# A change to a kernel

A Trainium2 kernel in raw Bass. Each change is traced through the code before it is run; then its result is given, and at the end why.

## The inputs

From the reference program:

~~~python
kernel_name = 'mk_flamingo_gated_d4_seqx_r8_5d793d'
~~~

The reference program's inputs, by name, type and shape:

~~~text
x: float32 [4, 256, 256]
ctx_2048: float32 [4, 256, 256]
g_xattn: float32 [4]
g_ffn: float32 [4]
L0_ffn_router_weight: float32 [8, 256]
L0_ffn_sh_gate: float32 [1024, 256]
L0_ffn_sh_up: float32 [1024, 256]
L0_ffn_sh_down: float32 [256, 1024]
L0_ffn_r_gate: float32 [128, 256]
L0_ffn_r_up: float32 [128, 256]
L0_ffn_r_down: float32 [256, 128]
L1_xattn_Wi: float32 [768, 16]
L1_xattn_bi: float32 [16]
L1_xattn_Wf: float32 [768, 16]
L1_xattn_bf: float32 [16]
L1_xattn_ln_scale: float32 [256]
L1_ffn_gate_w: float32 [8, 256]
L1_ffn_gate_proj: float32 [8, 176, 256]
L1_ffn_up_proj: float32 [8, 176, 256]
L1_ffn_down_proj: float32 [8, 256, 176]
L2_ffn_gate_w: float32 [8, 256]
L2_ffn_w1: float32 [8, 128, 256]
L2_ffn_w2: float32 [8, 256, 128]
L2_ffn_w3: float32 [8, 128, 256]
L2_ffn_ws1: float32 [128, 256]
L2_ffn_ws2: float32 [256, 128]
L2_ffn_ws3: float32 [128, 256]
L3_ffn_weight: float32 [256, 256]
L3_ffn_bias: float32 [256]
~~~

## The kernel

This version passes the check below. Parts that the changes do not touch are left out, as marked.

~~~python
from contextlib import ExitStack
import numpy as np
import concourse.bass as bass
from concourse import mybir
F32 = mybir.dt.float32
F32R = mybir.dt.float32r
BF16 = mybir.dt.bfloat16
I32 = mybir.dt.int32
ALU = mybir.AluOpType
ACT = mybir.ActivationFunctionType
X = mybir.AxisListType.X
P = 128
B, S, C = 4, 256, 256
NT = B * S // P
TB = S // P
KC = C // P
H, DH = 16, 16
# ... lines 18 to 30 left out
C_ID = 0
# ... lines 32 to 75 left out
        at = B_SEL + SEL_FIRST[part] * P
        g[:3 * E, at:at + len(expert)] = p[:3 * E, None] % E == np.array(expert)[None, :]
    return f, g
class Signal:
# ... lines 80 to 83 left out
    def tick(self, *event):
        assert self.step > 1 or event not in self.seen, event
        self.count += self.step
        self.seen[event] = self.count
        self.known[event] = self.count
        return self.sem, self.step
    def at(self, *event):
        if self.known.get("checked") and event not in self.known:
            print("UNKNOWN", self.sem, event)
        return self.sem, self.known.get(event, 1)
    def last(self):
        return self.sem, self.count
def flamingo(nc, known, x_in, ctx_in, ctxT_in, k01_in, k3_in, wff_in, wr_in, wg_in, gb_in, g_in, lns_in,
             w3_in, b3_in, cf_in, cb_in, out, layers=8):
    with ExitStack() as stack:
# ... lines 99 to 102 left out
        ps = stack.enter_context(nc.psum_tensor("ps", [P, 8, 512], F32))
        x = sb("x", [P, NT, C])
        xn = sb("xn", [P, B, TB, C])
        xrep = sb("xrep", [P, TB, H, 4, DH])
        ctx = sb("ctx", [P, NT, C])
        ctxT = sb("ctxT", [P, KC, B * S])
        vaug = sb("vaug", [P, 2, TB, H, HV])
# ... lines 110 to 117 left out
        mT = sb("mT", [P, 2, C], BF16)
        nm = sb("nm", [P, 2, 2, 2 * H])
        oT = sb("oT", [P, 2, C])
        small = sb("small", [P, 992])
        nat = sb("nat", [P, TB, H, 17])
# ... lines 123 to 125 left out
        ohr = sb("ohr", [P, B * H], F32R)
        ohb = sb("ohb", [P, H], BF16)
# ... lines 128 to 135 left out
        mv = sb("mv", [P, NT, 2])
        ve = sb("ve", [P, NT])
        rstd = sb("rstd", [P, NT])
        twT = sb("twT", [P, B * S], BF16)
# ... lines 140 to 142 left out
        qbd = arena[:].rearrange("p (u h s) -> p u h s", u=2, h=H)
# ... lines 144 to 149 left out
        ident = cf[:, C_ID:C_ID + P]
# ... lines 151 to 165 left out
        xb = xrep[:].rearrange("p t h r d -> p (t h r d)").bitcast(BF16)
        xqn = xb[:, 0:1024].rearrange("p (u t c) -> p u t c", u=2, t=TB)
        xqT = xb[:, 1024:2048].rearrange("p (u k s) -> p u k s", u=2, k=KC)
        wqy, wqm = (xrep[:].rearrange("p t h r d -> p (t h r d)")[:, n * 512:(n + 1) * 512] for n in range(2))
        w3q = xb[:, 2048:2560].rearrange("p (o c) -> p o c", o=2)
        w3T = xb[:, 2560:3072].rearrange("p (k o) -> p k o", k=KC)
        ws3 = xrep[:].rearrange("p t h r d -> p (t h r d)")[:, 1536:1792]
        def role(name):
            at = C_ROLE + ROLES.index(name)
            return cf[:, at:at + 1]
        sx = [signal(f"x_loaded{b}", 16) for b in range(B)]
        s_cf, s_cb, s_ctx, s_ctxT, s_small, s_b3 = (signal(n, 16) for n in (
            "cf_loaded", "cb_loaded", "ctx_loaded", "ctxT_loaded", "small_loaded", "late_loaded"))
        s_kraw = [signal(f"keys_loaded{u}", 16) for u in range(2)]
# ... lines 180 to 186 stand in the diff
        s = type("Signals", (), {n: signal(n) for n in names})
        def scaled_block(part, f):
            return (0 if f == 8 else None, f, f - 1 if f else None)[part]
        bank_of = {}
        for part in range(3):
            n, turned = 0, False
# ... lines 193 to 200 left out
        def bc(ap, *shape):
            return ap.broadcast_to([P, *shape])
        @block.sync
        def _(sp):
# ... lines 205 to 210 left out
            def load_weights(w):
                if w >= RR:
                    sp.wait_ge(*s.w_lo.at(w - RR))
                sp.dma_start(raww[:, w % RR, :], wff_in[w]).then_inc(*s_wraw[w % RR].tick(w))
            sp.dma_start(x[:, 0:TB, :], x_in[:, 0:TB, :]).then_inc(*sx[0].tick())
            sp.dma_start(cf[:, 0:C_FIRST], cf_in[:, 0:C_FIRST]).then_inc(*s_cf.tick("first"))
# ... lines 217 to 234 left out
            for w in range(RR, {1: 6, 2: 15, 3: 15, 4: 23, 5: 26}.get(layers, WBLOCKS)):
                load_weights(w)
                if w == 12:
                    sp.wait_ge(*s.x_done.at(2, B - 1))
# ... lines 239 to 244 left out
            for b in range(B):
                sp.wait_ge(*s.x_done.at(layers - 1, b))
                sp.dma_start(out[:, b * TB:(b + 1) * TB, :], x[:, b * TB:(b + 1) * TB, :]).then_inc(*s_out.tick(b))
            sp.wait_ge(*s_out.last())
        @block.tensor
        def _(pe):
            bank_read = {}
            def free(bank):
# ... lines 253 to 259 stand in the diff
                        pair = 2 * g + q
                        src = xrep[:, t, 2 * pair:2 * pair + 2, :, :].rearrange("p h r d -> p (h r d)")
                        mm = pe.transpose(ps[:, bank, q * C + t * P:q * C + (t + 1) * P], src, ident)
                mm.then_inc(*s.pe_q.tick(l, b, g))
# ... lines 264 to 274 stand in the diff
                    for t in range(TB):
                        free(t)
                        for o in range(2):
                            h = 2 * pair + o
                            pe.matmul(ps[:, t, o * S:(o + 1) * S], qbd[:, b % 2, h, t * P:(t + 1) * P],
                                      kst[:, b, pair * S:(pair + 1) * S], start=o == 0, stop=False,
                                      skip_group_check=True)
                        pe.matmul(ps[:, t, :].rearrange("p (o k) -> p o k", o=2)[:, :, t * P:(t + 1) * P], identb,
                                  maskn.unsqueeze(1).broadcast_to([P, 2, P]), start=False, stop=True,
                                  skip_group_check=True).then_inc(*s.pe_a.tick(0, b, pair, t))
                        bank_read[t] = s.rowmax.at(0, b, pair, t)
                def max_rows(b):
                    pe.wait_ge(*s.nm_done.at(0, b))
                    free(0)
                    for t in range(TB):
                        mm = pe.transpose(ps[0:32, 0, t * P:(t + 1) * P], nm[:, b % 2, t, :], ident)
                    mm.then_inc(*s.pe_m.tick(0, b))
                    bank_read[0] = s.m_st.at(0, b)
                def scores_T(b, pair):
                    bank = 2 + 2 * (pair % 2)
                    pe.wait_ge(*s.m_st.at(0, b))
                    free(bank)
                    for kt in range(TB):
# ... lines 298 to 300 left out
                        pe.matmul(whole, kst[:, b, pair * S + kt * P:pair * S + (kt + 1) * P],
                                  qbd[:, b % 2, 2 * pair:2 * pair + 2, q0:S], start=True, stop=False,
                                  skip_group_check=True)
                        for o in range(2):
                            h = 2 * pair + o
                            pe.matmul(whole[:, o, :], ohb[:, h:h + 1].broadcast_to([P, P]), mT[:, b % 2, q0:S],
                                      start=False, stop=False, skip_group_check=True)
                        mm = pe.matmul(whole[:, :, 0:P], identb, maskt.unsqueeze(1).broadcast_to([P, 2, P]),
                                       start=False, stop=True, skip_group_check=True)
                    mm.then_inc(*s.pe_b.tick(0, b, pair))
                    bank_read[bank] = s.p_done.at(0, b, pair)
                def values(b, pair):
                    pe.wait_ge(*s.p_done.at(0, b, pair))
                    if pair % 2 == 0:
                        free(6)
# ... lines 316 to 325 left out
                    bank_read[6] = s.o_sb.at(0, b, pair // 2)
# ... lines 327 to 335 left out
                for b in range(B):
                    pe.wait_ge(*s.vaug_done.at(0, b))
                    if b + 1 < B:
                        pe.wait_ge(*s.k_st.at(0, b + 1))
                    for pair in range(PAIRS + 1):
# ... lines 341 to 344 left out
                        elif b + 1 < B:
# ... lines 346 to 353 left out
            def tokens_T(l, b, bank):
                pe.wait_ge(*s.xn_done.at(l, b))
                free(bank)
                for k in range(KC):
                    for t in range(TB):
                        mm = pe.transpose(ps[:, bank, k * S + t * P:k * S + (t + 1) * P],
                                          xn[:, b, t, k * P:(k + 1) * P], ident)
# ... lines 361 to 366 stand in the diff
                    tokens_T(l, b, 4 + b)
                    bank_read[4 + b] = s.xT_lo.at(l, b)
                for t in range(NT):
                    if t % TB == 0:
                        pe.wait_ge(*s.xT_lo.at(l, t // TB))
# ... lines 372 to 377 left out
                mm.then_inc(*s.pe_lg.tick(part))
                def token_weights(i):
                    f, hh = divmod(i, 2)
                    e = scaled_block(part, f)
                    if e is not None:
# ... lines 383 to 386 left out
                        free(bank)
                        at = B_SEL + (SEL_FIRST[part] + e) * P
                        pe.matmul(ps[:, bank, :], cb[:, at:at + P], twT[:, hh * HALF:(hh + 1) * HALF],
                                  start=True, stop=True).then_inc(*s.pe_bc.tick(part, i))
                        bank_read[bank] = (s.bc_sb if part == 2 else s.h_done).at(part, i)
                def hidden(i):
                    f, hh = divmod(i, 2)
                    w = FFN_FIRST[part] + f
                    if hh == 0:
                        pe.wait_ge(*s.w_lo.at(w))
                    if part == 2:
                        token_weights(i)
                    for what, col, sig, reader in (("g", 0, s.pe_g, s.a1_done), ("u", 2 * P, s.pe_u, s.u_done)):
                        bank = bank_of[what, part, i]
                        free(bank)
# ... lines 402 to 408 left out
                        bank_read[bank] = reader.at(part, i)
                    if part < 2:
                        token_weights(i)
                def weights_T(part):
                    pe.wait_ge(*s.tw_done.at(part))
                    bank = bank_of["tw", part, None]
                    free(bank)
# ... lines 416 to 419 left out
                    bank_read[bank] = s.twT_done.at(part)
                    pe.wait_ge(*s.twT_done.at(part))
                twT_seen = {part: False}
                def down(i):
# ... lines 424 to 426 left out
                    if i == 0:
                        pe.wait_ge(*s.lg_read.at(part))
                    for tt in range(4):
                        t = 4 * hh + tt
                        n = 0
                        for ht, wt in ((hhi, whi), (hlo, whi), (hhi, wlo)):
                            mm = pe.matmul(ps[:, t // 2, (t % 2) * C:(t % 2 + 1) * C],
                                           ht[:, i % 3, tt * P:(tt + 1) * P], wt[:, w % WR, 4 * P:BLK],
# ... lines 435 to 444 left out
                for bank in range(4):
                    bank_read[bank] = s.x_done.at(l, bank)
            def attention1():
                for bank in (0, 1):
                    free(bank)
# ... lines 450 to 458 left out
                for b in range(B):
                    tokens_T(2, b, 4 + b)
                    bank_read[4 + b] = s.xT_hi.at(2, b)
                for b in range(B):
                    pe.wait_ge(*s.xT_hi.at(2, b))
# ... lines 464 to 467 left out
                for bank in (0, 1):
                    bank_read[bank] = s.gate_done.at("rows")
# ... lines 470 to 541 left out
                pe.transpose(ps[0:16, 7, 0:P], wmax, ident).then_inc(*s.pe_wmax.tick())
                for b in range(B):
                    pe.wait_ge(*s.vaug_done.at(2, b))
# ... lines 545 to 585 left out
            def attention3():
# ... lines 587 to 598 left out
                def queries(b, g, bank):
                    pe.wait_ge(*s.xn_done.at(6, b))
                    free(bank)
                    for o in range(2):
                        h = 2 * g + o
                        j = h % 4
                        mm = pe.matmul(ps[:, bank, o * S:(o + 1) * S], cf[:, C_REP + j * P:C_REP + (j + 1) * P],
                                       xn[:, b, h // 4, :], start=True, stop=True)
                    mm.then_inc(*s.pe_q.tick(6, b, g))
                    bank_read[bank] = s.q_st.at(6, b, g)
# ... lines 609 to 695 left out
            pe.wait_ge(*s_cf.last())
# ... lines 697 to 713 left out
        def _(act):
            copy, exp, tanh = ACT.Copy, ACT.Exp, ACT.Tanh
            def act_op(out_, in_, func, tick, **kw):
                return nc.scalar.activation(out_, in_, func, **kw).then_inc(*tick)
            def keys(l, b, names):
                act.wait_ge(*s_kraw[b % 2].at(b, l == 3))
                if l == 3 and b == 0:
                    act.wait_ge(*s.pe_a.at(2, B - 1, PAIRS - 1))
                act_op(kst[:, b, :], rawk[:, b % 2, :], copy, s.k_hi.tick(l, b), scale=role(names))
            def queries(l, b, g, bank, name):
                act.wait_ge(*s.pe_q.at(l, b, g))
                if g >= 2:
                    act.wait_ge(*s.q_st.at(l, b, g - 2))
                elif b:
                    act.wait_ge(*s.q_st.at(l, b - 1, 2 + g))
                act_op(qtmp[:, g % 2, :], ps[:, bank, :], copy, s.q_hi.tick(l, b, g), scale=role(name))
# ... lines 730 to 734 left out
            def outputs(l, b, g):
                act.wait_ge(*s.pe_pv.at(l, b, 2 * g + 1))
                if g >= 2:
                    act.wait_ge(*s.pe_o.at(l, b, g - 2))
                elif b:
                    act.wait_ge(*s.pe_o.at(l, b - 1, g + 2))
                act_op(oT[:, g % 2, :], ps[:, 6, 0:S], copy, s.o_sb.tick(l, b, g))
            def attention0():
# ... lines 743 to 748 left out
                for b in range(B):
                    for pair in range(PAIRS + 1):
# ... lines 751 to 761 left out
                        if pair == 4 and b + 2 < B:
                            keys(0, b + 2, "k1")
                        if pair >= 2 and pair % 2 == 0:
                            outputs(0, b, pair // 2 - 1)
                            if b + 2 < B:
                                queries(0, b + 2, pair // 2 - 1, 7, "q1")
            def tokens_T(l, b, dst, bank, sig):
                act.wait_ge(*s.pe_xT.at(l, b))
                act_op(dst[:, :, b * S:(b + 1) * S], ps[:, bank, :].rearrange("p (k s) -> p k s", k=KC), copy,
                       sig.tick(l, b))
            def feed_forward(part):
# ... lines 773 to 776 left out
                elif part == 1:
                    act.wait_ge(*s.pe_a.at(2, B - 1, PAIRS - 1))
                for b in range(B):
                    tokens_T(l, b, xTh, 4 + b, s.xT_hi)
# ... lines 781 to 784 left out
                def token_weights(i):
                    if part == 2 and i < n and scaled(i):
# ... lines 787 to 789 left out
                        act_op(tmpf[:, 4 + i % 2, :], ps[:, bank_of["bc", part, i], :], copy, s.bc_sb.tick(part, i))
# ... lines 791 to 800 left out
                def high(i):
# ... lines 802 to 804 left out
                    act_op(hhi[:, i % 3, :], tmpf[:, 2 + i % 2, :], copy, s.h_hi.tick(part, i))
                if part == 0:
                    act.wait_ge(*s.pe_lg.at(part))
                if part < 2:
                    act.wait_ge(*s.lg_read.at(part))
                    act.wait_ge(*s.v_step.at("e2", part))
                    act_op(small[:, 400:408], small[:, 392:400], exp, s.a_step.tick("e2", part))
                else:
                    act.wait_ge(*s.v_step.at("neg", part))
                    act_op(small[:, 64:128], small[:, 64:128], exp, s.a_step.tick("neg", part))
                turned = False
                for i in range(n):
                    if scaled(i) and not turned:
# ... lines 818 to 820 left out
                        act_op(twT[0:3 * E, :], ps[0:3 * E, bank_of["tw", part, None], :].bitcast(BF16), copy,
# ... lines 822 to 831 left out
                    if part == 1 and i in K3_ITEMS:
                        keys(3, K3_ITEMS.index(i), "k31")
                high(n - 1)
            def attention1():
                for b in range(B):
                    tokens_T(2, b, xT32, 4 + b, s.xT_hi)
# ... lines 838 to 842 left out
                act_op(stA, rows[:, 4, :], copy, s.a_step.tick("sa"), scale=role("m1"))
                act_op(stG, rows[:, 5, :], copy, s.a_step.tick("sg"), scale=role("n1"))
                act.wait_ge(*s.pe_E.at())
                act_op(rows[:, 6:8, :].rearrange("p a s -> p (a s)"), ps[:, 2, :], exp, s.E_done.tick())
                for g in range(PAIRS // 2):
                    queries(2, 0, g, 4 + g % 2, "q1")
                for b in range(B):
                    for pair in range(PAIRS + 2):
# ... lines 851 to 856 left out
                        if 5 <= pair < 9 and b + 1 < B:
                            queries(2, b + 1, pair - 5, 4 + pair % 2, "q1")
                        if pair >= 3 and pair % 2:
                            outputs(2, b, (pair - 3) // 2)
                        if pair >= 4 and pair % 2 == 0:
                            natural(b, pair // 2 - 2)
                    natural(b, 3)
            def natural(b, g):
                act.wait_ge(*s.pe_o.at(2, b, g))
# ... lines 866 to 872 stand in the diff
                    quantised(4, b)
            def quantised(l, b):
                act.wait_ge(*s.pe_qT.at(l, b))
                if b >= 2:
                    act.wait_ge(*s.pe_b.at(l, b - 2, 1))
                act_op(xqT[:, b % 2, :, :], ps[:, 6 + b % 2, 0:S].bitcast(BF16).rearrange("p (k s) -> p k s", k=KC),
                       copy, s.qT.tick(l, b))
            def attention3():
                act.wait_ge(*s.pe_wT.at("w3"))
                act_op(ws3, ps[:, 4, 0:C], copy, s.a_step.tick("ws3"))
                act_op(w3T.rearrange("p k o -> p (k o)"), ps[:, 5, 0:C].bitcast(BF16), copy, s.wT.tick("w3"))
                for g in range(H3 // 2):
                    queries(6, 0, g, 6 + g % 2, "q31")
                for g in range(H3 // 2):
                    queries(6, 1, g, 6, "q31")
                max_rows(6, 0)
                for b in range(B):
                    for h in range(H3 + 1):
# ... lines 891 to 896 left out
                        elif b + 1 < B:
                            max_rows(6, b + 1)
                        if h >= 2 and h % 2 == 0 and b + 2 < B:
                            queries(6, b + 2, h // 2 - 1, 6, "q31")
# ... lines 901 to 903 left out
            act.wait_ge(*s_cf.last())
            act.wait_ge(*s_kraw[0].at(0, False))
            act_op(kst[:, 0, :], rawk[:, 0, :], copy, s.k_hi.tick(0, 0), scale=role("k1"))
# ... lines 907 to 925 left out
        def _(pool):
            def rounded(dst, src, tick):
                return nc.gpsimd.tensor_scalar(dst, src, 1.0, 0.0, ALU.mult, ALU.add).then_inc(*tick)
            def rstd_of(l, b):
                pool.wait_ge(*s.v_step.at("ve", l, b))
                nc.gpsimd.tensor_tensor(rstd[:, b * TB:(b + 1) * TB], ve[:, b * TB:(b + 1) * TB],
                                        cf[:, C_HALF:C_HALF + 2], ALU.pow).then_inc(*s.rstd_done.tick(l, b))
            def values(l, b):
                if b >= 2:
                    pool.wait_ge(*s.pe_pv.at(l, b - 2, PAIRS - 1))
                elif l == 2:
                    pool.wait_ge(*s.pe_pv.at(0, b + 2, PAIRS - 1))
                nc.gpsimd.tensor_scalar(vaug[:, b % 2, :, :, 0:DH],
                                        ctx[:, b * TB:(b + 1) * TB, :].rearrange("p t (h d) -> p t h d", h=H),
                                        1.0, 0.0, ALU.mult, ALU.add).then_inc(*s.vaug_done.tick(l, b))
            def normalise(l, b):
                if l == 2:
                    pool.wait_ge(*s.pe_xT.at(1, b))
                if l == 3:
                    pool.wait_ge(*s.pe_xT.at(2, b))
                if l == 4:
                    pool.wait_ge(*s.pe_xT.at(3, b))
                if l == 6:
                    pool.wait_ge(*s.pe_xT.at(5, b))
                if l == 7:
                    pool.wait_ge(*s.pe_q.at(6, b, 3))
                rstd_of(l, b)
                pool.wait_ge(*s.rstd_done.at(l, b))
                for t in range(TB):
                    tt = b * TB + t
                    ins = nc.gpsimd.tensor_scalar(xn[:, b, t, :], x[:, tt, :], mv[:, tt, 0:1], rstd[:, tt:tt + 1],
                                                  ALU.subtract, ALU.mult)
                ins.then_inc(*s.xn_done.tick(l, b))
            def replicate(l, b):
                pool.wait_ge(*s.rstd_done.at(l, b))
                if b:
                    pool.wait_ge(*s.pe_q.at(l, b - 1, 3))
                for t in range(TB):
                    tt = b * TB + t
                    ins = nc.gpsimd.tensor_scalar(
                        xrep[:, t, :, :, :],
                        x[:, tt, :].rearrange("p (h d) -> p h d", h=H).unsqueeze(2).broadcast_to([P, H, 4, DH]),
                        mv[:, tt, 0:1], rstd[:, tt:tt + 1], ALU.subtract, ALU.mult)
                ins.then_inc(*s.xrep_done.tick(l, b))
            def clear_queries(l, u):
                zeros = qbd.bitcast(F32)
                pool.wait_ge(*s.g_step.last())
                nc.gpsimd.memset(zeros[0:64, u, 1::2, :], 0.0).then_inc(*s.g_step.tick("z", l, u))
                pool.wait_ge(*s.g_step.last())
                nc.gpsimd.memset(zeros[64:P, u, 0::2, :], 0.0).then_inc(*s.zeroed.tick(l, u))
                pool.wait_ge(*s.zeroed.last())
            def head_rstd(b):
                pool.wait_ge(*s.v_step.at("var", b))
# ... lines 979 to 982 left out
            def split_weights(w):
# ... lines 984 to 988 left out
                rounded(whi[:, w % WR, :], raww[:, w % RR, :], s.w_hi.tick(w))
                pool.wait_ge(*s.w_hi.at(w))
                nc.gpsimd.tensor_tensor(wlo[:, w % WR, :], raww[:, w % RR, :], whi[:, w % WR, :].bitcast(F32),
                                        ALU.subtract).then_inc(*s.w_lo.tick(w))
            def feed_forward(part):
                for i in range(2 * FFN_BLOCKS[part]):
                    pool.wait_ge(*s.h_hi.at(part, i))
                    if i >= 3:
                        pool.wait_ge(*s.pe_down.at(part, i - 3))
                    nc.gpsimd.tensor_tensor(hlo[:, i % 3, :], tmpf[:, 2 + i % 2, :], hhi[:, i % 3, :].bitcast(F32),
                                            ALU.subtract).then_inc(*s.h_lo.tick(part, i))
                    if i % 2:
# ... lines 1001 to 1027 stand in the diff
                    values(0, b + 2)
                if layers > 1:
                    normalise(1, b)
            if layers > 1:
                feed_forward(0)
            if layers > 2:
# ... lines 1034 to 1037 left out
                clear_queries(2, 0)
                replicate(2, 0)
                clear_queries(2, 1)
                values(2, 1)
                for b in range(B):
# ... lines 1043 to 1046 left out
                    nc.gpsimd.tensor_tensor(ks.rearrange("p (h d) -> p h d", h=H),
                                            ctx[:, b * TB, :].rearrange("p (h d) -> p h d", h=H),
                                            En[:, 0, 32 * b:32 * b + H].unsqueeze(2).broadcast_to([P, H, DH]),
# ... lines 1050 to 1052 left out
                    if b + 1 < B:
                        replicate(2, b + 1)
# ... lines 1055 to 1072 left out
        def _(dve):
            V = nc.vector
            AL = ALU
            def link(ins, *event):
                ins.then_inc(*s.v_step.tick(*(event or ("n", s.v_step.count))))
                dve.wait_ge(*s.v_step.last())
            def wait_last(sig):
                dve.wait_ge(*sig.last())
            def xt(b):
                return x[:, b * TB:(b + 1) * TB, :]
            def statistics(l, b):
                if l == 0:
                    dve.wait_ge(*sx[b].at())
                else:
                    dve.wait_ge(*s.x_done.at(l - 1, b))
                for t in range(b * TB, (b + 1) * TB):
                    ins = V.bn_stats(stats[:, t, :], x[:, t, :])
                    if t % TB == 0:
                        ins.then_inc(*s.v_step.tick("st", l, t))
                link(ins)
                for t in range(b * TB, (b + 1) * TB):
                    ins = V.bn_aggr(mv[:, t, :], stats[:, t, :])
                    if t % TB == 0:
                        ins.then_inc(*s.v_step.tick("mv", l, t))
# ... lines 1097 to 1102 stand in the diff
                                       AL.mult, AL.add).then_inc(*s.k_st.tick(l, b))
            def queries(l, b, g, bank):
# ... lines 1105 to 1111 stand in the diff
                    ins = V.scalar_tensor_tensor(
                        qbd[rr, b % 2, 4 * g + o:4 * g + 4:2, :], ps[rr, bank, :].rearrange("p (q s) -> p q s", q=2),
                        role("q2")[rr], qtmp[rr, g % 2, :].bitcast(F32).rearrange("p (q s) -> p q s", q=2),
                        AL.mult, AL.add)
                    ins.then_inc(*(s.q_st.tick(l, b, g) if o else s.v_step.tick("q", l, b, g)))
            def max_rows(l, b):
                dve.wait_ge(*s.m_hi.at(l, b))
                V.scalar_tensor_tensor(mT[0:32, b % 2, :], ps[0:32, 0 if l == 0 else 7, 0:S], role("m2")[0:32], mT[0:32, b % 2, :],
# ... lines 1120 to 1124 left out
                        dve.wait_ge(*s.pe_m.at(0, b - 2))
                    V.tensor_reduce(nm[:, b % 2, t, 2 * pair:2 * pair + 2],
                                    ps[:, t, :].rearrange("p (o k) -> p o k", o=2)[:, :, 0:(t + 1) * P],
                                    X, AL.max, negate=True).then_inc(*s.rowmax.tick(0, b, pair, t))
            def both_rows(l, b, heads):
                wait_last(s.rowmax)
# ... lines 1131 to 1137 stand in the diff
                V.tensor_tensor(y, o[:, :, :, 0:DH], r.unsqueeze(3).broadcast_to([P, TB, 4, DH]),
                                AL.mult).then_inc(*s.nat_done.tick(0, b, g))
                wait_last(s.nat_done)
                xs = xt(b)[:, :, 64 * g:64 * g + 64]
                V.scalar_tensor_tensor(xs, small[:, 128:256].rearrange("p (t d) -> p t d", t=TB), tg[:, 0:1], xs,
                                       AL.mult, AL.add).then_inc(
                    *(s.x_done.tick(0, b) if g == 3 else s.v_step.tick("o", b, g)))
                if g < 3:
                    wait_last(s.v_step)
            def attention0():
# ... lines 1148 to 1153 stand in the diff
                    if pair % 2:
                        queries(0, 1, pair // 2, 7)
                both_rows(0, 0, H)
                max_rows(0, 0)
                keys(0, 1, "k2")
                statistics(0, 3)
                for b in range(B):
# ... lines 1161 to 1179 stand in the diff
                                xTh[:, :, b * S:(b + 1) * S].bitcast(F32), AL.subtract).then_inc(*s.xT_lo.tick(l, b))
            def cols(at, *shape):
                n = int(np.prod(shape))
                ap = small[:, at:at + n]
                if len(shape) == 2:
                    ap = ap.rearrange("p (t e) -> p t e", t=shape[0])
                return ap
            def over_experts(ap):
                return ap.unsqueeze(2).broadcast_to([P, NT, E])
            def routing(part):
# ... lines 1190 to 1194 left out
                rev = cf[:, C_REV:C_REV + E].unsqueeze(1).broadcast_to([P, NT, E])
                dve.wait_ge(*s.pe_lg.at(part))
                lg = ps[:, 0, 0:16 * NT].rearrange("p (t e) -> p t e", t=NT)
                link(V.tensor_copy(u, lg[:, :, E:2 * E]))
                V.tensor_tensor(v, lg[:, :, 0:E], u, AL.add).then_inc(*s.lg_read.tick(part))
                wait_last(s.lg_read)
# ... lines 1201 to 1217 left out
                else:
                    link(V.tensor_tensor(d, m[1], m[0], AL.subtract), "e2", part)
# ... lines 1220 to 1231 left out
                link(V.tensor_tensor(tw, tw, tw3[:, :, 0, :], AL.subtract))
                link(V.tensor_copy(tw3[:, :, 1, :], tw))
                V.tensor_tensor(tw3[:, :, 2, :], tw, tw3[:, :, 1, :], AL.subtract).then_inc(*s.tw_done.tick(part))
# ... lines 1235 to 1238 left out
            def quantise_context(c, step):
                src = ctxT[:].rearrange("p k (g c) -> p (k g) c", c=P)[:, 4 * c:4 * c + 4, :]
                if step == 0:
                    link(V.tensor_tensor(wqy.rearrange("p (g c) -> p g c", g=4), src,
                                         winv[:, 4 * c:4 * c + 4].unsqueeze(2).broadcast_to([P, 4, P]), AL.mult))
                elif step == 1:
                    link(V.tensor_scalar(wqm.bitcast(I32), wqy.bitcast(I32), 0x7F800000, None, AL.bitwise_and))
                    link(V.tensor_scalar(wqm, wqm, 2.0 ** -6, 1.5 * 2.0 ** 20, AL.max, AL.mult))
                elif step == 2:
                    link(V.tensor_tensor(wqy, wqy, wqm, AL.add))
                else:
                    V.tensor_tensor(wqT.rearrange("p k s -> p (k s)")[:, c * 512:(c + 1) * 512], wqy, wqm,
                                    AL.subtract).then_inc(*s.wq_done.tick(c))
                    wait_last(s.wq_done)
            def quantise_weights(step):
                w_max, wsc, w_inv = small[:, 928:930], small[:, 930:932], small[:, 932:934]
                if step == 0:
                    dve.wait_ge(*s_b3.last())
# ... lines 1257 to 1259 left out
                elif step == 1:
                    for o in range(2):
                        link(V.tensor_scalar(w3y[:, o * C:(o + 1) * C], w3[:, o, :], w_inv[:, o:o + 1], 1.5 * 2.0 ** 23,
                                             AL.mult, AL.add))
                        link(V.tensor_scalar(wd3[:, o, :], ident, wsc[:, o:o + 1], None, AL.mult))
# ... lines 1265 to 1330 left out
            def attention1():
# ... lines 1332 to 1347 left out
                wait_last(s.v_step)
                E_ = tmpf[:, 0, :]
                V.tensor_scalar(E_[:, 0:P], a[:, 0:P], g[:, P - 1:P], None, AL.subtract).then_inc(*s.gate_done.tick("ag"))
                link(V.tensor_scalar(E_[:, P:2 * P], g[:, P:S], g[:, P - 1:P], -1.0, AL.subtract, AL.mult))
                V.scalar_tensor_tensor(E_[:, S:2 * S], F, -1.0, g, AL.mult, AL.subtract).then_inc(*s.gate_done.tick("E"))
# ... lines 1353 to 1360 left out
                V.tensor_scalar(wdiag, ident[0:16, 0:16], small[0:16, 576:577], None, AL.mult).then_inc(
                    *s.wmx.tick("diag"))
                for b in range(B):
                    for pair in range(PAIRS + 2):
# ... lines 1365 to 1385 left out
                        if pair == 5:
                            dve.wait_ge(*s.pe_hoff.at(b))
                            V.tensor_scalar(hoff, ps[:, 5, 0:272], DH ** -0.5, None, AL.mult).then_inc(
                                *s.v_step.tick("off", b))
                            wait_last(s.v_step)
# ... lines 1391 to 1406 left out
            def divide1(b):
                dve.wait_ge(*s.nat_copied.at(b, 3))
# ... lines 1409 to 1417 left out
            def centre1(b):
# ... lines 1419 to 1425 left out
                link(V.tensor_scalar(var, var, 1.0 / DH, 1e-6, AL.mult, AL.add), "var", b)
            def finish1(b):
                dve.wait_ge(*s.var_done.at(b))
                rs = small[:, 832:864].rearrange("p (t h) -> p t h", t=TB)
                link(V.tensor_tensor(h4, h4, rs.unsqueeze(3).broadcast_to([P, TB, H, DH]), AL.mult))
                link(V.tensor_tensor(hm, hm, lns[:].unsqueeze(1).broadcast_to([P, TB, C]), AL.mult))
                V.scalar_tensor_tensor(xt(b), hm, tg[:, 1:2], xt(b), AL.mult, AL.add).then_inc(*s.x_done.tick(2, b))
                if layers > 3:
                    statistics(3, b)
            def to_e4m3(dst, y, m):
# ... lines 1436 to 1438 left out
                return V.tensor_tensor(dst, y, m, AL.subtract)
            def attention2():
                for b in range(B):
                    statistics(4, b)
                for b in range(B):
                    dve.wait_ge(*s.xn_done.at(4, b))
# ... lines 1445 to 1453 left out
                    link(V.tensor_tensor(cs, sx_.rearrange("p (t k) -> p t k", t=TB).unsqueeze(3).broadcast_to([P, TB, KC, 2]),
                                         wscale.rearrange("p (k g) -> p k g", k=KC)[:, :, 2 * b:2 * b + 2].unsqueeze(1).broadcast_to(
# ... lines 1456 to 1458 left out
                    link(V.tensor_tensor(y.rearrange("p (g c) -> p g c", g=4), g4,
                                         ix.unsqueeze(2).broadcast_to([P, 4, P]), AL.mult))
# ... lines 1461 to 1466 left out
            def add2(b):
                cs = small[:, 112 + 8 * (b % 2):120 + 8 * (b % 2)]
                for t in range(TB):
                    dve.wait_ge(*s.pe_b.at(4, b, t))
                    bank = (b * TB + t) % 4
                    for k in range(KC):
                        for n in range(2):
                            c = t * 4 + k * 2 + n
                            xs = x[:, b * TB + t, n * P:(n + 1) * P]
                            ins = V.scalar_tensor_tensor(xs, ps[:, bank, k * S + n * P:k * S + (n + 1) * P],
                                                         cs[:, c:c + 1], xs, AL.mult, AL.add)
                            if k and n:
                                ins.then_inc(*(s.x_done.tick(4, b) if t else s.v_step.tick("tile", b)))
                            else:
                                ins.then_inc(*s.v_step.tick("add2", b, t, k, n))
                                if k == 0 and n == 1:
                                    wait_last(s.v_step)
                if layers > 5:
                    statistics(5, b)
            def attention3():
                for b in range(B):
                    statistics(6, b)
                def queries3(b, g, bank):
                    dve.wait_ge(*s.q_hi.at(6, b, g))
                    if b >= 2:
                        dve.wait_ge(*s.pe_b.at(6, b - 2, 2 * g + 1))
                    V.scalar_tensor_tensor(q3[:, b % 2, 2 * g:2 * g + 2, :],
                                           ps[:, bank, :].rearrange("p (q s) -> p q s", q=2), role("q32"),
                                           qtmp[:, g % 2, :].bitcast(F32).rearrange("p (q s) -> p q s", q=2),
                                           AL.mult, AL.add).then_inc(*s.q_st.tick(6, b, g))
# ... lines 1497 to 1502 left out
                def outputs3(b, q):
# ... lines 1504 to 1507 left out
                    V.tensor_tensor(y, ps[:, bank, 0:S], r, AL.mult).then_inc(*s.nat_done.tick(6, b, q))
                    wait_last(s.nat_done)
                    xs = x[:, b * TB + q, :]
                    V.scalar_tensor_tensor(xs, y, tg[:, 3:4], xs, AL.mult, AL.add).then_inc(
                        *(s.x_done.tick(6, b) if q else s.v_step.tick("o3", b)))
                    if q == 0:
                        wait_last(s.v_step)
                for g in range(H3 // 2):
                    queries3(0, g, 6 + g % 2)
                for h in range(H3):
                    row_maxima3(0, h)
                    if h % 2:
                        queries3(1, h // 2, 6)
                both_rows(6, 0, H3)
                max_rows(6, 0)
                for b in range(B):
                    for h in range(H3 + 1):
                        if b + 1 < B and h < H3:
                            row_maxima3(b + 1, h)
                        if b + 1 < B and h == H3 - 1:
                            both_rows(6, b + 1, H3)
                        if b + 1 < B and h == H3:
# ... lines 1530 to 1537 stand in the diff
            def to_int8(dst, y):
                link(V.tensor_scalar(y, y, 1.5 * 2.0 ** 23, 127.0, AL.subtract, AL.min))
                return V.tensor_scalar(dst, y, -128.0, None, AL.max)
            def feed_forward3():
                for b in range(B):
                    dve.wait_ge(*s.xn_done.at(7, b))
# ... lines 1544 to 1557 left out
            def add3(b):
                dve.wait_ge(*s.wT.at("w3"))
                y = tmpf[:, 4 + b % 2, :].rearrange("p (t c) -> p t c", t=TB)
                for t in range(TB):
                    dve.wait_ge(*s.pe_b.at(7, b, t))
                    at = 528 + 2 * (b % 2) + t
                    link(V.scalar_tensor_tensor(y[:, t, :], ps[:, (b * TB + t) % 4, 0:C], small[:, at:at + 1], ws3,
# ... lines 1565 to 1574 stand in the diff
            link(V.tensor_copy(wrs[:, :, :, 0:E], wr[:]))
            link(V.tensor_tensor(wrs[:, :, :, E:2 * E], wr[:], wrs[:, :, :, 0:E].bitcast(F32), AL.subtract))
            V.tensor_tensor(wg[:, 2:4, :, :], wg[:, 2:4, :, :], wg[:, 4:6, :, :], AL.add).then_inc(*s.prep.tick("wg"))
            if layers > 0:
                attention0()
            if layers > 1:
# ... lines 1581 to 1593 left out
def kernel(x, ctx_2048, g_xattn, g_ffn, L0_ffn_router_weight, L0_ffn_sh_gate, L0_ffn_sh_up, L0_ffn_sh_down,
# ... lines 1595 to 1622 left out
    wi, wf = (np.asarray(w).reshape(6, P, H).transpose(1, 0, 2) for w in (L1_xattn_Wi, L1_xattn_Wf))
    wg = np.stack([np.concatenate([w, w], 2) for w in (wi, wf)], 2)
    gb = np.stack([np.tile(np.asarray(v), 8) for v in (L1_xattn_bi, L1_xattn_bf)], 1)
    gates = np.broadcast_to(np.concatenate([np.asarray(g_xattn), np.asarray(g_ffn)]), (P, 8))
    cf, cb = constants()
    import ml_dtypes
    ins = {
# ... lines 1630 to 1633 left out
        "in_lns": A(np.broadcast_to(np.asarray(L1_xattn_ln_scale), (P, C))), "in_w3": tiles(L3_ffn_weight),
        "in_b3": A(np.broadcast_to(np.asarray(L3_ffn_bias), (P, C))), "in_cf": cf, "in_cb": cb.astype(ml_dtypes.bfloat16),
    }
    def program(known):
        nc = bacc.Bacc("TRN2", target_bir_lowering=False, num_devices=1)
        args = [nc.dram_tensor(n, a.shape, mybir.dt.from_np(a.dtype), kind="ExternalInput").ap() for n, a in ins.items()]
# ... lines 1640 to 1648 left out
    r = run_bass_kernel_spmd(nc, [ins], core_ids=[0])
    y = r.results[0]["out"]
    return A(y.transpose(1, 0, 2)).reshape(B, S, C)
~~~

## The check

Each version is built for the chip and then run in the instruction-level simulator with its race detector on. The run must end, and the outputs must be finite and agree with the reference within bounds. A version can fail by a data race, a semaphore race, a deadlock, NaN or inf, wrong values, a read of memory that it has not written, or a refusal by the build. The simulator fills memory that was never written with NaN and refuses most reads of bytes that still belong to an earlier tile.

## Change 1, to the kernel above

~~~diff
--- before.py
+++ after.py
@@ -180,7 +180,7 @@
         s_wraw = [signal(f"weights_loaded{u}", 16) for u in range(RR)]
         s_out = signal("out_stored", 16)
         names = """a_step v_step g_step pe_q q_hi q_st k_hi k_st pe_a rowmax nm_done pe_m m_hi m_st pe_b p_done pe_pv
-            o_sb pe_o x_done rstd_done xn_done xrep_done vaug_done w_hi w_lo pe_xT xT_hi xT_lo pe_lg lg_read tw_done
+            o_sb pe_o x_done rstd_done xn_done xrep_early xrep_done vaug_done w_hi w_lo pe_xT xT_hi xT_lo pe_lg lg_read tw_done
             pe_tw twT_done pe_g pe_u pe_bc bc_sb th_done a1_done h_done u_done h_hi h_lo pe_down pe_gate gate_done
             pe_E E_done nat_copied ks_done pe_kv kv_done pe_hoff nat_done c_done var_done prep tgd zeroed pe_r3 pe_den
             wq_done pe_wmax wmx pe_wbc pe_wT wT pe_qT qT pe_mm3 q_done""".split()
@@ -253,7 +253,7 @@
                 if bank in bank_read:
                     pe.wait_ge(*bank_read[bank])
             def transpose_queries(l, b, g, bank):
-                pe.wait_ge(*s.xrep_done.at(l, b))
+                pe.wait_ge(*(s.xrep_early if (l, b) < (0, 2) else s.xrep_done).at(l, b))
                 free(bank)
                 for q in range(2):
                     for t in range(TB):
@@ -264,11 +264,11 @@
                 bank_read[bank] = s.q_st.at(l, b, g)
             def out_transposes(l, b, g):
                 pe.wait_ge(*s.o_sb.at(l, b, g))
-                free(7)
+                free("outputs")
                 for t in range(TB):
-                    mm = pe.transpose(ps[:, 7, t * P:(t + 1) * P], oT[:, g % 2, t * P:(t + 1) * P], ident)
+                    mm = pe.transpose(ps[:, 6, S + t * P:S + (t + 1) * P], oT[:, g % 2, t * P:(t + 1) * P], ident)
                 mm.then_inc(*s.pe_o.tick(l, b, g))
-                bank_read[7] = s.nat_done.at(l, b, g) if l == 0 else s.nat_copied.at(b, g)
+                bank_read["outputs"] = s.nat_done.at(l, b, g) if l == 0 else s.nat_copied.at(b, g)
             def attention0():
                 def scores(b, pair):
                     pe.wait_ge(*s.q_st.at(0, b, pair // 2))
@@ -361,6 +361,7 @@
                 mm.then_inc(*s.pe_xT.tick(l, b))
             def feed_forward(part):
                 l = 2 * part + 1
+                free("outputs")
                 for bank in range(4):
                     free(bank)
                 for b in range(B):
@@ -866,7 +867,7 @@
                 if b:
                     act.wait_ge(*s.v_step.at("nat", b - 1))
                 act_op(nat[:, :, 4 * g:4 * g + 4, :],
-                       ps[:, 7, 0:S].rearrange("p (t h d) -> p t h d", t=TB, h=4)[:, :, :, 0:17], copy,
+                       ps[:, 6, S:2 * S].rearrange("p (t h d) -> p t h d", t=TB, h=4)[:, :, :, 0:17], copy,
                        s.nat_copied.tick(b, g))
             def attention2():
                 for b in range(B):
@@ -1001,27 +1002,24 @@
                         w = FFN_FIRST[part] + i // 2 + WR - 1
                         if w < WBLOCKS:
                             split_weights(w)
+            nc.gpsimd.memset(mT[:], 0.0).then_inc(*s.g_step.tick("mT"))
+            pool.wait_ge(*s_cf.last())
+            rstd_of(0, 0)
+            rstd_of(0, 1)
+            clear_queries(0, 1)
             nc.gpsimd.memset(vaug[:], 0.0).then_inc(*s.g_step.tick("va"))
-            nc.gpsimd.memset(mT[:], 0.0).then_inc(*s.g_step.tick("mT"))
-            nc.gpsimd.memset(twT[:], 0.0).then_inc(*s.g_step.tick("twT"))
             pool.wait_ge(*s.g_step.at("va"))
             nc.gpsimd.memset(vaug[:, :, :, :, DH:DH + 1], 1.0).then_inc(*s.g_step.tick("one"))
-            clear_queries(0, 0)
-            pool.wait_ge(*s_cf.last())
-            rstd_of(0, 0)
-            replicate(0, 0)
-            clear_queries(0, 1)
-            rstd_of(0, 1)
-            replicate(0, 1)
             pool.wait_ge(*s_ctx.at())
             pool.wait_ge(*s.g_step.at("one"))
             values(0, 0)
             rstd_of(0, 2)
             replicate(0, 2)
             values(0, 1)
+            rstd_of(0, 3)
+            nc.gpsimd.memset(twT[:], 0.0).then_inc(*s.g_step.tick("twT"))
             for w in range(WR - 1):
                 split_weights(w)
-            rstd_of(0, 3)
             replicate(0, 3)
             for b in range(B):
                 if b + 2 < B:
@@ -1097,6 +1095,16 @@
                 link(ins)
                 V.tensor_scalar(ve[:, b * TB:(b + 1) * TB], mv[:, b * TB:(b + 1) * TB, 1], 1e-5, None,
                                 AL.add).then_inc(*s.v_step.tick("ve", l, b))
+            def replicate(l, b):
+                dve.wait_ge(*s.rstd_done.at(l, b))
+                if b:
+                    dve.wait_ge(*s.pe_q.at(l, b - 1, 3))
+                for t in range(TB):
+                    tt = b * TB + t
+                    ins = V.tensor_scalar(xrep[:, t, :, :, :],
+                                          x[:, tt, :].rearrange("p (h d) -> p h d", h=H).unsqueeze(2).broadcast_to([P, H, 4, DH]),
+                                          mv[:, tt, 0:1], rstd[:, tt:tt + 1], AL.subtract, AL.mult)
+                    ins.then_inc(*(s.xrep_early.tick(l, b) if t else s.v_step.tick("xrep", l, b)))
             def keys(l, b, name):
                 dve.wait_ge(*s.k_hi.at(l, b))
                 V.scalar_tensor_tensor(kst[:, b, :], rawk[:, b % 2, :], role(name), kst[:, b, :].bitcast(F32),
@@ -1105,7 +1113,7 @@
                 dve.wait_ge(*s.q_hi.at(l, b, g))
                 if b >= 2:
                     dve.wait_ge(*(s.pe_b if l == 0 else s.pe_a).at(l, b - 2, 2 * g + 1))
-                elif g == 0:
+                elif g == 0 and (l or b):
                     dve.wait_ge(*s.zeroed.at(l, b))
                 for o in range(2):
                     rr = slice(64 * o, 64 * o + 64)
@@ -1131,7 +1139,7 @@
                 V.tensor_copy(nm[:, b % 2, :, H:H + heads], nm[:, b % 2, :, 0:heads]).then_inc(*s.nm_done.tick(l, b))
             def outputs0(b, g):
                 dve.wait_ge(*s.pe_o.at(0, b, g))
-                o = ps[:, 7, 0:S].rearrange("p (t h d) -> p t h d", t=TB, h=4)
+                o = ps[:, 6, S:2 * S].rearrange("p (t h d) -> p t h d", t=TB, h=4)
                 r = small[:, 0:8].rearrange("p (t h) -> p t h", t=TB)
                 y = small[:, 128:256].rearrange("p (t h d) -> p t h d", t=TB, h=4)
                 link(V.reciprocal(r.unsqueeze(3), o[:, :, :, DH:DH + 1]))
@@ -1148,6 +1156,7 @@
                 dve.wait_ge(*s.tgd.at())
                 for g in range(PAIRS // 2):
                     queries(0, 0, g, 6 + g % 2)
+                replicate(0, 1)
                 statistics(0, 2)
                 for pair in range(PAIRS):
                     row_maxima(0, pair)
@@ -1161,19 +1170,25 @@
                     for pair in range(PAIRS + 1):
                         if b + 1 < B and pair < PAIRS:
                             row_maxima(b + 1, pair)
-                        if pair == 5 and b + 2 < B:
-                            keys(0, b + 2, "k2")
                         if b + 1 < B and pair == PAIRS - 1:
                             both_rows(0, b + 1, H)
                         if b + 1 < B and pair == PAIRS:
                             max_rows(0, b + 1)
-                        if pair >= 3 and pair % 2:
-                            outputs0(b, pair // 2 - 1)
-                        if pair >= 2 and pair % 2 == 0 and b + 2 < B:
-                            queries(0, b + 2, pair // 2 - 1, 7)
-                    outputs0(b, 3)
-                    if layers > 1:
-                        statistics(1, b)
+                        if 1 <= b < B - 1 and pair == 0:
+                            queries(0, b + 1, 3, 7)
+                        if b + 2 < B and pair >= 3 and pair % 2:
+                            queries(0, b + 2, (pair - 3) // 2, 7)
+                        if b and pair == 1:
+                            outputs0(b - 1, 3)
+                            if layers > 1:
+                                statistics(1, b - 1)
+                        if pair >= 4 and pair % 2 == 0:
+                            outputs0(b, pair // 2 - 2)
+                        if pair == 5 and b + 2 < B:
+                            keys(0, b + 2, "k2")
+                outputs0(B - 1, 3)
+                if layers > 1:
+                    statistics(1, B - 1)
             def tokens_T(l, b):
                 dve.wait_ge(*s.xT_hi.at(l, b))
                 V.tensor_tensor(xTl[:, :, b * S:(b + 1) * S], ps[:, 4 + b, :].rearrange("p (k s) -> p k s", k=KC),
@@ -1530,8 +1545,10 @@
                             max_rows(6, b + 1)
                         if h == 5:
                             outputs3(b, 0)
-                        if h >= 2 and h % 2 == 0 and b + 2 < B:
-                            queries3(b + 2, h // 2 - 1, 6)
+                        if h == 0 and 1 <= b < B - 1:
+                            queries3(b + 1, 3, 6)
+                        if h >= 3 and h % 2 and b + 2 < B:
+                            queries3(b + 2, (h - 3) // 2, 6)
                     outputs3(b, 1)
                     if layers > 7:
                         statistics(7, b)
@@ -1565,10 +1582,13 @@
                                                 AL.mult, AL.mult), "y", b, t)
                 link(V.tensor_tensor(y, y, b3[:].unsqueeze(1).broadcast_to([P, TB, C]), AL.add))
                 V.scalar_tensor_tensor(xt(b), y, tg[:, 7:8], xt(b), AL.mult, AL.add).then_inc(*s.x_done.tick(7, b))
+            link(V.memset(qbd.bitcast(F32)[0:64, 0, 1::2, :], 0.0))
+            link(V.memset(qbd.bitcast(F32)[64:P, 0, 0::2, :], 0.0))
             statistics(0, 0)
+            statistics(0, 1)
+            replicate(0, 0)
             dve.wait_ge(*s_cf.last())
             keys(0, 0, "k2")
-            statistics(0, 1)
             link(V.tensor_copy(ohr[:], cf[:, C_OH:C_OH + B * H]))
             link(V.tensor_copy(ohb[:], cf[:, C_OH:C_OH + H]), "oh")
             dve.wait_ge(*s_small.last())
~~~

### Trace

1. Hunks in order.
 - Names: new semaphore `xrep_early`.
 - PE `transpose_queries`: waits `xrep_early` for (0,0) and (0,1), else `xrep_done`.
 - PE `out_transposes`: moves from bank 7 columns 0..255 to bank 6 columns 256..511, with bookkeeping key `"outputs"`.
 - PE `feed_forward`: adds `free("outputs")`.
 - ACT `natural`: reads bank 6 columns 256..511.
 - Pool prologue: drops `clear_queries(0, 0)` and replicates 0 and 1; moves the `vaug` and `twT` memsets and `rstd_of(0, 3)`.
 - DVE: gains `replicate`; drops one `zeroed` wait; `outputs0` reads bank 6; attention0 and attention3 loops are reordered; two memsets of `qbd` open the queue.

2. Early replicas. DVE runs `statistics(0, 0)`, `statistics(0, 1)`, `replicate(0, 0)`. The last waits `rstd_done(0, 0)`. Pool issues both `rstd_of` calls after `mT` and `s_cf`, waiting for `ve` (0,0) and (0,1), which DVE has already produced. No cycle. Tile t=0 ticks `v_step` and t=1 ticks `xrep_early`, on one FIFO engine, as `queries` does with `v_step` and `q_st`. For b=1 the overwrite of `xrep` waits `pe_q(0,0,3)`, whose consumers, `queries(0,0,0..3)`, precede it on DVE. Pool `replicate(0, 2)` waits `pe_q(0,1,3)`, which PE reaches only after `xrep_early(0,1)`. The three writers are chained.

3. Is `qbd` zeroed before PE reads it? Half u=0: DVE memsets under `link`, each followed by a wait on `v_step.last()`, precede `queries(0,0,0)` on that engine; PE waits `q_st`. Half u=1: `elif g == 0 and (l or b)` still waits `zeroed(0,1)`. Shapes match those in `clear_queries`.

4. Does `mT` still precede its ACT write? `clear_queries(0, 1)` begins with `pool.wait_ge(*s.g_step.last())`, value 1, which is `mT`. DVE passes `zeroed(0,1)` before `queries(0,1,0)`, hence before `both_rows(0,0,H)`, hence before `pe_m(0,0)`. Ordered. `vaug`: memset, wait `va`, ones, wait `one`, then values; closed by those waits. For `twT`, the wait before ACT's write is in lines left out.

5. Pool after `values(0, 1)`: `rstd_of(0, 3)` waits `ve(0,3)`, which follows `keys(0, 1, "k2")` on DVE. Nothing on the printed path to it needs `split_weights`, so the earlier position does not stall anything circularly.

6. attention0 on DVE, b=0: pairs 3, 5, 7 give `queries(0,2,0..2)`; pairs 4, 6, 8 give `outputs0(0,0..2)`. At b=1, pair 0 gives `queries(0,2,3)` and pair 1 gives `outputs0(0,3)`. b=2 supplies `queries(0,3,3)`; b=3 supplies `outputs0(2,3)`, and the tail `outputs0(3,3)`. Every (b,g) occurs once. ACT g=2 at pair 6 waits `q_st(0,2,0)`, available at pair 3; g=3 at pair 8 waits `q_st(0,2,1)`, available at pair 5. Pool `normalise(1,0)` waits for DVE b=1 pair 1, whose `row_maxima(2,1)` needs query group 0 only. Pool's `replicate(0,3)` comes earlier and waits `pe_q(0,2,3)`, needing `q_st(0,2,2)` from pair 7. No cycle in the printed lines; the exact PE interleaving is left out.

7. attention3: h=3, 5, 7 give groups 0..2 and h=0 of the next b gives group 3. ACT group 1 of b=3 waits `q_st(6,2,3)`, supplied at b=1, h=0. Coverage is complete.

8. Bank 6 lower half: ACT `outputs` reads `ps[:, 6, 0:S]`; PE `values` fills it after `free(6)`, with `bank_read[6] = s.o_sb.at(0, b, pair // 2)`. Upper half: PE transposes after `o_sb(l,b,g)`, DVE reads `ps[:, 6, S:2 * S]` in `reciprocal` and `tensor_tensor`, and `nat_done` is recorded only under `"outputs"`. Bytes are disjoint: columns 0..255 and 256..511. But one bank holds 512 fp32, so both halves are in the same 2 KiB bank and all four quadrants.

9. Does a wait keep PE out of bank 6 during `outputs0(b,0)`? `values(b,2)` calls `free(6)`, meeting `o_sb(0,b,0)`, which is met before `pe_o(0,b,0)` can even be produced. `values(b,3)` calls no `free(6)`. `nat_done(0,b,0)` is awaited by PE only at `out_transposes(b,1)`, which needs `o_sb(0,b,1)`, hence `values(b,2)` and `values(b,3)` first. If `out_transposes(b,0)` comes after those two in the hidden order, the same question returns with ACT's `o_sb(0,b,1)` read, which no printed wait orders with DVE's read.

10. Could the score chain order it? At b=3 there is no `row_maxima`, so PE's scores for a next batch do not throttle it against DVE. There `values(3,2)` and ACT's later output copy have no printed wait on `nat_done(0,3,0)`. Layer 2 repeats the pattern: ACT `natural` reads the upper half while `values` may write the lower.

11. The Trainium skill's PSUM page states that two different engines on the same bank and quadrant at once raise `PSUM_COLLISION` even on disjoint columns, reads against reads included, and that the hardware does not arbitrate. The old code had the transposes in bank 7, under `free(7)`; the key `"outputs"` separates two halves of one physical bank.

12. Accumulation bits: a transpose clears the bank's bits, but PE is in order and transposes occur between `values` calls. Whether an accumulation spans two calls is in lines left out; no finding.

13. `feed_forward` with `free("outputs")` covers the last upper-half read before `tokens_T` reuses bank 6. That handover closes.

14. Weighing: queue order, zeroing and coverage hold. The only fault found is the unordered sharing of bank 6 by PE, ACT and DVE, first met in layer 0. Because the bytes are disjoint, a detector that compares addresses alone would let it pass, which leaves real doubt. The forecast is a PSUM bank conflict.

Verdict before the run: it fails with a data race (chance of passing: 45 in 100).

### Result

The version failed with a data race.

~~~text
PsumBankConflict: PSUM bank conflict (core 0): DVE READ(ps) and the earlier PE WRITE(ps) both use PSUM bank 6, partitions 64-95, and nothing orders them: the earlier instruction is PE instruction #172 and engine DVE is only synchronized with PE instructions through #170.
Prior Instruction I-433 :  PE Matmult out=[dt.float32@ps_set+265344:[[4096, 32], [1, 128]]] in=[dt.float32@tmpf_set+512:[[3072, 128], [1, 128]], dt.float32@vaug_set+704:[[2048, 128], [1, 32]]] start_tensor_calc=False stop_tensor_calc=True tile_size=(128, 32) tile_position=(0, 64) 
Current Instruction I-6304 : DVE Reciprocal wait:S[pe_o]>=1 out=[dt.float32@small_set:[[992, 128], [1, 8]]] in=[dt.float32@ps_set+3344:[[4096, 128], [32, 8]]]  update:S[v_step]++1
~~~

## Trying a fix

Steps 8 to 10 found this: PE #172, writing partitions 64-95 at column 128, is `values(0, 3)`; DVE's `Reciprocal`, ordered only through PE #170, reads upper bank 6. Layer 0's `values` must await `nat_done`; layer 2 returns to bank 7, since its likely equivalent writer is left out.

~~~diff
--- before.py
+++ after.py
@@ -264,10 +264,11 @@
                 bank_read[bank] = s.q_st.at(l, b, g)
             def out_transposes(l, b, g):
+                key, bank, at = ("outputs", 6, S) if l == 0 else (7, 7, 0)
                 pe.wait_ge(*s.o_sb.at(l, b, g))
-                free("outputs")
+                free(key)
                 for t in range(TB):
-                    mm = pe.transpose(ps[:, 6, S + t * P:S + (t + 1) * P], oT[:, g % 2, t * P:(t + 1) * P], ident)
+                    mm = pe.transpose(ps[:, bank, at + t * P:at + (t + 1) * P], oT[:, g % 2, t * P:(t + 1) * P], ident)
                 mm.then_inc(*s.pe_o.tick(l, b, g))
-                bank_read["outputs"] = s.nat_done.at(l, b, g) if l == 0 else s.nat_copied.at(b, g)
+                bank_read[key] = s.nat_done.at(l, b, g) if l == 0 else s.nat_copied.at(b, g)
             def attention0():
                 def scores(b, pair):
@@ -312,4 +313,5 @@
                 def values(b, pair):
                     pe.wait_ge(*s.p_done.at(0, b, pair))
+                    free("outputs")
                     if pair % 2 == 0:
                         free(6)
@@ -868,5 +870,5 @@
                     act.wait_ge(*s.v_step.at("nat", b - 1))
                 act_op(nat[:, :, 4 * g:4 * g + 4, :],
-                       ps[:, 6, S:2 * S].rearrange("p (t h d) -> p t h d", t=TB, h=4)[:, :, :, 0:17], copy,
+                       ps[:, 7, 0:S].rearrange("p (t h d) -> p t h d", t=TB, h=4)[:, :, :, 0:17], copy,
                        s.nat_copied.tick(b, g))
             def attention2():
~~~

Every layer 0 `values` call now follows DVE's read of the last transposed outputs, so ACT's later read through `pe_pv` follows it too; layer 2 uses its former bank and key. The new risk is a deadlock: DVE runs `row_maxima(b + 1, pair)` before `outputs0`, so PE must issue those scores before the waiting `values`. The instruction count around #170 suggests that it does. The left-out ACT order and a hidden fault in attention3 leave some doubt. Chance of passing: 76 in 100.

The patched version passed the check.

The run confirms that the patch builds, ends and passes the check; it was not run on a chip. It cures the fault: each layer 0 `values` now waits for `nat_done` of the last transposed group. It gives up the overlap of `values` with that DVE read, and the move in layer 2. That hunk guards against a writer in left-out lines, and no run tested it alone. The scores' place before `values` was likewise a guess.

## Why change 1 failed

The rule that decides it is in the message and the Trainium skill's PSUM page: two engines on one bank and quadrant must be ordered, even at disjoint columns. The page measures `PSUM_COLLISION` and wrong reads, so a run on the chip could raise that error and read wrong data whenever the accesses overlap. Before the change, separate banks protected these lines: `values` wrote bank 6, the transposes bank 7 under `free(7)`.

The trace in hindsight. Steps 8, 9 and 11 decided it, and they hold: disjoint columns of one bank, `"outputs"` separate from 6, and no `free(6)` in `values(b,3)`.

Step 9 left open where `out_transposes(b,0)` falls among the `values` calls. The message settles it for the first group of batch 0: DVE's wait for `pe_o` reaches no further than PE #170, so those transposes come before PE #172 in `values(0,3)`. Step 10 argued from batch 3.

Step 14's doubt about an address-only detector is settled: the check works by bank and partitions.

Steps 9, 10 and 12 rested partly on left-out PE lines. The ACT against DVE reads and the layer 2 `natural` overlap were not run to a report. The patched version orders the first by its wait in `values`, and avoids the second by putting layer 2's transposed outputs in bank 7.

To carry over. When a change packs two buffers into one PSUM bank, check that waits order every pair of engines on that bank and quadrant; release bookkeeping split by columns does not by itself order them.
